# A change to a kernel

A Trainium2 kernel in raw Bass. Each change is traced through the code before it is run; then its result is given, and at the end why.

## The inputs

From the reference program:

~~~python
kernel_name = 'mk_prb_d2_jaxref_r8_92b0a2'
~~~

The reference program's inputs, by name, type and shape:

~~~text
L0_attn_x: float32 [1, 2048, 128]
L0_attn_norm_weight: float32 [128]
L0_attn_Wk: float32 [64, 128]
L0_attn_Wv: float32 [128, 128]
L0_attn_Wq: float32 [64, 128]
L0_attn_eta: float32 [64]
L0_attn_Wout: float32 [128, 128]
L0_ffn_w_gate: float32 [128, 16]
L0_ffn_w_noise: float32 [128, 16]
L0_ffn_W1: float32 [16, 128, 256]
L0_ffn_b1: float32 [16, 256]
L0_ffn_W2: float32 [16, 256, 128]
L0_ffn_b2: float32 [16, 128]
L1_attn_wq: float32 [1, 128, 128]
L1_attn_wk: float32 [1, 128, 128]
L1_attn_wv: float32 [1, 128, 128]
L1_attn_wo: float32 [128, 128]
L1_ffn_w1_w: float32 [512, 128]
L1_ffn_w1_s: float32 [512]
L1_ffn_w2_w: float32 [512, 128]
L1_ffn_w2_s: float32 [512]
L1_ffn_h1_w: float32 [512, 512]
L1_ffn_h1_s: float32 [512]
L1_ffn_h2_w: float32 [512, 512]
L1_ffn_h2_s: float32 [512]
L1_ffn_w3_w: float32 [128, 512]
L1_ffn_w3_s: float32 [128]
~~~

## The kernel

This version passes the check below. Parts that the changes do not touch are left out, as marked.

~~~python
from contextlib import ExitStack
import numpy as np
import concourse.bass as bass
from concourse import mybir
ALU = mybir.AluOpType
ACT = mybir.ActivationFunctionType
AX = mybir.AxisListType
F32 = mybir.dt.float32
I32 = mybir.dt.int32
F16 = mybir.dt.float16
P = 128
T, D = 2048, 128
NT = T // P
F = 64
HALF = 16
S = T // HALF
L = 2 * HALF
W = S - 1
SH = S // 2 + 1
N = float(F * D)
BANK = 512
EPS_LN, EPS_RMS, ETA_MIN = 1e-5, 1e-6, 1e-6
EXPERT = 1
EH = 256
HID = 512
TOLERANCE = 2.0 ** -12
HT4 = HID // P
ROT = 64
ZC = 256
LOW = 2.0 ** 11
LIMIT = 2.0 ** 15
C_ID, C_CAUSAL, C_ONES, C_END = 0, 128, 256, 384
RW = L + 2
R_N, R_0, R_CD, R_D, R_G, R_T, R_Q, R_B, R_R, R_E, R_X = range(L, L + 11)
R_Z = R_R + (R_R - R_D)
R_END = R_Z + 1
SCAN = R_X - R_N + 1
EO_STEP = 25
def shape_constants():
    c = np.zeros((P, C_END), np.float32)
    i = np.arange(P)
    c[:, C_ID:C_ID + P] = np.eye(P)
    c[:, C_CAUSAL:C_CAUSAL + P] = np.where(i[None, :] > i[:, None], -1e30, 0.0)
    c[:, C_ONES:C_ONES + P] = 1.0
    return c
class Order:
    def __init__(self, engine, semaphore):
        self.engine, self.semaphore, self.n, self.offset = engine, semaphore, 0, 0
    def did(self, instruction):
        instruction.then_inc(self.semaphore, 1)
        self.n += 1
        return self.n
    def need(self, n):
        self.engine.wait_ge(self.semaphore, n + self.offset)
def program(nc, a, out):
    with ExitStack() as ctx:
        def sb(name, shape, dt=F32):
            return ctx.enter_context(nc.sbuf_tensor(name, shape, dt))
        def sem(name):
            return ctx.enter_context(nc.semaphore(name))
        x = sb("x", [P, NT, D])
        xn = sb("xn", [P, NT, D])
        xT = sb("xT", [P, T])
        con = sb("con", [P, C_END])
# ... lines 65 to 75 left out
        b2e = sb("b2e", [P, D])
        st = sb("st", [P, NT, 6])
        mv = sb("mv", [P, NT, 2])
        lnt = sb("lnt", [P, 7, NT])
        mxb = sb("mxb", [P, 40])
        rsums = sb("rsums", [P, 40])
        small = sb("small", [P, 40])
        arena = sb("arena", [P, 45000])
        at = [0]
        def take(n):
            at[0] += n
            return arena[:, at[0] - n:at[0]]
# ... lines 88 to 92 left out
        HT = take(2 * T).rearrange("p (h t) -> p h t", h=2)
        cosT, sinT = arena[:, a_tab:a_tab + T], arena[:, a_tab + T:a_tab + 2 * T]
        a_blocks = at[0]
        KU = take(SH * 2 * L).rearrange("p (c t i) -> p c t i", c=SH, t=2)
        UXf = take(SH * 2 * (HALF + 1))
        UX = UXf.rearrange("p (c h j) -> p c h j", c=SH, h=2)
        VT = take(T + HALF)
        VX = take(S * (HALF + 1)).rearrange("p (s j) -> p s j", s=S)
        xrT = take(T)
        KE = take(SH * HALF)
        QT, QE = take(T // 2), xT[:, 0:T // 2]
        XR = arena[:, at[0]:at[0] + T].rearrange("p (n d) -> p n d", n=NT)
        Gf = take((HALF + 1) * S)
        G = Gf.rearrange("p (j s) -> p j s", j=HALF + 1)
        CC = take(6 * (L + 1) * L)[0:W].rearrange("p (q j t) -> p q j t", q=6, j=L + 1)
        GG = take(L * L)[0:W].rearrange("p (j t) -> p j t", j=L)
        VC = take(L * L)[0:W].rearrange("p (j l) -> p j l", j=L)
# ... lines 110 to 112 left out
        ST = STf.rearrange("p (r t) -> p r t", t=RW)
        lane = take(12 * L)[0:W].rearrange("p (r t) -> p r t", t=L)
        VB, MM, KD, FD, M2, MR, MZ, DVS, VJJ, SB, T0, T1 = range(12)
        SG = take(L * SCAN)[0:W].rearrange("p (j k) -> p j k", k=SCAN)
        WS = take(L * SCAN)[0:W].rearrange("p (j k) -> p j k", k=SCAN)
        HG = take((L + 1) * 3)[0:W].rearrange("p (j k) -> p j k", k=3)
        S3 = take(L * 3)[0:W].rearrange("p (j k) -> p j k", k=3)
        SQ = take(L)[0:W]
# ... lines 121 to 126 left out
        VW, WSUM = (take(D)[0:L] for _ in range(2))
        MW = take(D)
        a_oj = at[0]
        OJf = take(sum(n * n for n in range(L - 1)))
        OJ, o_ = [], 0
        for j in range(L - 2):
# ... lines 133 to 135 left out
        KF = OJf[0:F, 0:T]
        MS, MQ, DIAG = OJf[0:F, 2 * T:2 * T + D], OJf[0:F, 2 * T + D:2 * T + 2 * D], OJf[:, 2 * T + 2 * D:2 * T + 3 * D]
        MT = OJf[:, 2 * T + 3 * D:2 * T + 3 * D + F]
# ... lines 139 to 142 left out
        def second(n):
            b_at[0] += n
            return arena[:, b_at[0] - n:b_at[0]]
# ... lines 146 to 149 left out
        qT1, kT1 = second(T), second(T)
        V1 = second(T).rearrange("p (n e) -> p n e", n=NT)
        hAf, hBf = second(HT4 * T), second(HT4 * T)
        hAH, hAL, hBH, hBL = (h[:, i * HT4 * T // 2:(i + 1) * HT4 * T // 2].bitcast(F16).rearrange("p (m t) -> p m t", m=HT4)
                              for h in (hAf, hBf) for i in range(2))
        Pr = [second(T) for _ in range(2)]
        PT = [second(T), xn[:, :, :].rearrange("p n d -> p (n d)")]
        assert max(b_at[0], at[0]) <= 45000, (b_at, at)
        TURN = [hBf[:, T * c:T * c + 2 * BANK].rearrange("p (k t) -> p k t", k=2) for c in range(2)]
        xd = hBf[:, T + 2 * BANK:T + 3 * BANK]
        h1S, h2S = (hBf[:, c:c + HT4 * HID].rearrange("p (k o) -> p k o", k=HT4) for c in (2 * T, 0))
        WC = [hBf[:, T + HID * i:T + HID * (i + 1)] for i in range(4)]
        gate_ = [hBf[:, 3 * T + ZC * i:3 * T + ZC * (i + 1)] for i in range(8)]
        TH, ZA, ZG, zd = gate_[0:3], gate_[3:6] + [second(ZC) for _ in range(3)], gate_[6], gate_[7]
        NZ = len(ZA)
        FP, RP = ([q[:, BANK * i:BANK * (i + 1)] for i in range(4)] for q in (qT1, kT1))
        fin, ysc = V1, Pr[0]
        def weights_of(i):
            return (w1T, w2T, w3T.rearrange("p m e -> p (m e)"))[i] if i < 3 else (h1S, h2S)[(i - 3) // 4][:, (i - 3) % 4, :]
        h1G, h2G = (q.rearrange("p (k o) -> p k o", k=HT4) for q in (qT1, kT1))
        gA, gB, gC, gz = (hAf[:, T * i:T * (i + 1)].rearrange("p (m t) -> p m t", m=HT4) for i in range(4))
# ... lines 171 to 175 left out
        PS = ctx.enter_context(nc.psum_tensor("PS", [P, 8, BANK], F32))
# ... lines 177 to 201 left out
            sem(n) for n in ("rows_ready", "sum_done", "sq_rows_ready", "sq_done", "var_s_ready", "sd_s_ready"))
        gmt_done, gmt_act, gmw_done, gmw_act = (sem(n) for n in ("gmt_done", "gmt_act", "gmw_done", "gmw_act"))
        tab_in, small_in, h_in = sem("tab_in"), sem("small_in"), [sem(f"h_in{i}") for i in range(2)]
        var2_ready, sd2_ready, shift_ready, xn2_act, xn2_dve, xt2_done, xt2_act = (
            sem(n) for n in ("var2_ready", "sd2_ready", "shift_ready", "xn2_act", "xn2_dve", "xt2_done", "xt2_act"))
        wvo_done, wvo_act, turn_done, skip_done, skip_act, rope_dve, turned_dve, turned_pool = (
            sem(n) for n in ("wvo_done", "wvo_act", "turn_done", "skip_done", "skip_act", "rope_dve", "turned_dve", "turned_pool"))
        v1_done, v1_act = sem("v1_done"), sem("v1_act")
        s_done, bias_ready, p_ready, pt_done, pt_act, pv_done, pv_read = (
            sem(n) for n in ("s_done", "bias_ready", "p_ready", "pt_done", "pt_act", "pv_done", "pv_read"))
        z_done, tanh_ready, hA_ready = sem("z_done"), sem("tanh_ready"), sem("hA_ready")
        g1_done, g1_act, g2_done, g2_act, y_done, out_ready = (
            sem(n) for n in ("g1_done", "g1_act", "g2_done", "g2_act", "y_done", "out_ready"))
        scales_ready = sem("scales_ready")
        w16_ready, xh_act, xl_ready, gate_high, gate_low, wsq_act, wc_ready, tern_ready, rest_ready, low_ready, pool2_order = (
            sem(n) for n in ("w16_ready", "xh_act", "xl_ready", "gate_high", "gate_low", "wsq_act", "wc_ready", "tern_ready", "rest_ready", "low_ready", "pool2_order"))
        sums_ready, sums_done, reach_ready, fits_ready, fits_done, fits_set = (sem(n) for n in ("sums_ready", "sums_done", "reach_ready", "fits_ready", "fits_done", "fits_set"))
        gw_in, gz_done, gt_ready, ga_ready, gh_done, gb_ready, gy_done, gy_read, net_order = (
            sem(n) for n in ("gw_in", "gz_done", "gt_ready", "ga_ready", "gh_done", "gb_ready", "gy_done", "gy_read", "net_order"))
        out_sem, out_again = sem("out_sem"), sem("out_again")
        def bank(b, rows=P, cols=BANK):
            return PS[0:rows, b, 0:cols]
        def groups_of(t):
            before = sum((u + 4) // 4 for u in range(t))
            return [(before + k, c, min(4, t + 1 - c)) for k, c in enumerate(range(0, t + 1, 4))]
        NU = HT4 * T // ZC
        counts = [3] * 8 + [2] * 4 + [0] * 5
        GATE_TILE = [list(range(sum(counts[:t]), sum(counts[:t + 1]))) for t in range(NT + 1)]
        GATE_BANK = [(6, 3, 2)[k] for n in counts for k in range(n)]
        GATE_AFTER = [max([w for w in range(u) if GATE_BANK[w] == GATE_BANK[u]], default=None) for u in range(NU)]
        assert len(GATE_BANK) == NU
        V_RUNS = [(b, s0, min(26, S - s0)) for b, s0 in zip((7, 2, 3, 5, 6), range(0, S, 26))]
        KU_RUNS = [(b, c0, min(15, SH - c0)) for b, c0 in zip((4, 7, 0, 1, 2), range(0, SH, 15))]
        K2 = BANK // HALF
        BLOCKS = [(slice(0, HALF), slice(0, L)), (slice(HALF, L), slice(HALF, L))]
        LANE_RUNS = [(0, 5, 0), (5, 5, 0), (10, 5, 0), (15, 2, 0), (17, 5, 1), (22, 5, 1), (27, 5, 1), (32, 1, 1)]
        block = ctx.enter_context(nc.Block())
        x_dram = a["L0_attn_x"].rearrange("b (n p) d -> p (b n) d", p=P)
        out_dram = out.rearrange("b (n p) d -> p (b n) d", p=P)
        @block.sync
        def _(sp):
            for c in range(4):
                sp.dma_start(x[:, 4 * c:4 * c + 4, :], x_dram[:, 4 * c:4 * c + 4, :]).then_inc(x_in[c], 16)
            sp.dma_start(normw[:], a["L0_attn_norm_weight"].rearrange("(d o) -> d o", o=1)).then_inc(early_in, 16)
            sp.dma_start(etac[0:F, :], a["L0_attn_eta"].rearrange("(d o) -> d o", o=1)).then_inc(eta_in, 16)
            sp.dma_start(etac[F:P, :], a["L0_attn_eta"].rearrange("(d o) -> d o", o=1)).then_inc(eta_in, 16)
            sp.dma_start(w1e[:], a["L0_ffn_W1"][EXPERT]).then_inc(moe_in, 16)
            sp.dma_start(w2e[:], a["L0_ffn_W2"][EXPERT].rearrange("(k p) o -> p k o", p=P)).then_inc(moe_in, 16)
            sp.dma_start(b1e[:], a["b1_by_partition"][EXPERT]).then_inc(moe_in, 16)
            sp.dma_start(b2e[:], a["L0_ffn_b2"][EXPERT:EXPERT + 1, :].broadcast_to([P, D])).then_inc(moe_in, 16)
            sp.dma_start(wqT[:], a["WqT"]).then_inc(late_in, 16)
            sp.dma_start(woutT[:], a["WoutT"]).then_inc(late_in, 16)
            for dst, n in ((wturn, "w_turn"), (wswap, "w_swap"), (wskip, "w_skip"), (wvT2, "wv_T"), (wo, "L1_attn_wo"), (w1T, "w1_T"), (w2T, "w2_T"),
                           (w3T, "w3_T"), (s1, "s1"), (s2, "s2"), (sh1, "sh1"), (sh2, "sh2")):
                sp.dma_start(dst, a[n]).then_inc(small_in, 16)
# ... lines 257 to 269 left out
        def general_path(engine, run):
            engine.wait_ge(flag_set, 1)
            agreed = engine.value_load(flag[0:1, 0:1], min_val=0, max_val=1)
            with engine.If(agreed == 0):
                run()
        def network_general_path(engine, run):
            engine.wait_ge(fits_set, 1)
            fit = engine.value_load(fits_flag[0:1, 0:1], min_val=0, max_val=1)
            with engine.If(fit == 0):
                run()
        @block.tensor
        def _(pe):
            mm, tr = nc.tensor.matmul, nc.tensor.transpose
            pe.wait_ge(early_in, 16 * 4)
            for n in range(NT):
                pe.wait_ge(xr_ready, n + 1)
                i = tr(PS[:, n // 4, (n % 4) * P:(n % 4 + 1) * P], XR[:, n, :], ident)
# ... lines 287 to 290 left out
            for b, c in enumerate(range(0, SH * HALF, BANK)):
                n = min(BANK, SH * HALF - c)
                for hf in range(2):
                    t0 = hf * (T - SH * HALF)
# ... lines 295 to 297 left out
                if b != 1:
                    i.then_inc(k_done, 1)
            for ch in range(4):
                mm(bank(ch), wvT[:, :], xrT[:, ch * BANK:(ch + 1) * BANK], start=True, stop=True).then_inc(v_done, 1)
            pe.wait_ge(late_in, 32)
            pe.wait_ge(vt_ready, 2)
            for hf in range(2):
                for b in range(2):
                    ch = 2 * hf + b
                    i = mm(PS[64 * hf:64 * hf + F, b, :], wqT[:, :], xrT[:, ch * BANK:(ch + 1) * BANK], start=True, stop=True)
            i.then_inc(q_done, 1)
            pe.wait_ge(set_once, 17)
            def values_gram(r):
                b, s0, cnt = V_RUNS[r]
                pe.wait_ge(vt_ready, min((s0 + cnt) * HALF // BANK, 3) + 1)
                pe.wait_ge(vx_ready, (s0 + cnt - 1) * HALF // BANK + 1)
                if r >= 1:
                    pe.wait_ge(vt_ready, 4)
                if r >= 3:
                    pe.wait_ge(k_ready, 2)
                for s in range(s0, s0 + cnt):
                    i = mm(PS[0:L, b, (s - s0) * (HALF + 1):(s - s0 + 1) * (HALF + 1)], VT[:, HALF * s:HALF * s + L], VX[:, s, :], start=True, stop=True)
                i.then_inc(vgram_done, 1)
            def keys_gram(r):
                b, c0, cnt = KU_RUNS[r]
                pe.wait_ge(ku_ready, 3 if r < 2 else 6)
                pe.wait_ge(ku_act, 2 if r < 2 else 4)
                if r == 1:
                    pe.wait_ge(vgram_act, 1)
# ... lines 327 to 345 left out
            for b, (r0, cnt, behind) in enumerate(LANE_RUNS):
                for r in range(r0, r0 + cnt):
                    j = (HALF if r == 0 else r - 1) if not behind else r - 1 - HALF
                    i = tr(PS[0:W, b, (r - r0) * 3 * L:(r - r0 + 1) * 3 * L], G[0:3 * L, j, behind:behind + W], ident[0:3 * L, 0:3 * L])
                i.then_inc(lanes_done, 1)
            pe.wait_ge(xn_ready, NT)
            for n in range(NT):
                if n % 4 == 0:
                    pe.wait_ge(lanes_act, n // 4 + 1)
# ... lines 355 to 367 left out
            for h in range(2):
                for ch in range(4):
                    mm(bank((4, 0)[h] + ch), w1e[:, h * P:(h + 1) * P], xT[:, ch * BANK:(ch + 1) * BANK], start=True, stop=True).then_inc(eh_done, 1)
            pe.wait_ge(small_in, 16 * 13)
            pe.wait_ge(eh_act, 8)
            mm(PS[:, 7, 0:D], wvT2, wo, start=True, stop=True).then_inc(wvo_done, 1)
            pe.wait_ge(w_ready, EO_STEP)
            for n in range(NT):
                for h in range(2):
                    i = mm(PS[:, n // 4, (n % 4) * P:(n % 4 + 1) * P], HT[:, h, n * P:(n + 1) * P], w2e[:, h, :], start=(h == 0 and n % 4 == 0), stop=False)
# ... lines 378 to 408 left out
            pe.wait_ge(q_ready, 1)
            for n in range(NT):
                h0 = F * (n // (NT // 2))
                i = mm(PS[:, n // 4, (n % 4) * P:(n % 4 + 1) * P], QT[h0:h0 + F, n % (NT // 2) * P:(n % (NT // 2) + 1) * P], MW[h0:h0 + F, :], start=False, stop=(n % 4 == 3))
                if n % 4 == 3:
                    i.then_inc(ao_done, 1)
            def normed(c):
                b = 4 * ((c + 1) % 2)
                pe.wait_ge(xn2_act, 2 * c + 2)
                pe.wait_ge(xn2_dve, 2 * c + 2)
                if c >= 2:
                    pe.wait_ge(xt2_act, c - 1)
                for n in range(4 * c, 4 * c + 4):
                    i = tr(PS[:, b, (n % 4) * P:(n % 4 + 1) * P], xn[:, n, :], ident)
                i.then_inc(xt2_done, 1)
            def projected(c):
                b = 4 * ((c + 1) % 2)
                xc = xT[:, c * BANK:(c + 1) * BANK]
                pe.wait_ge(xt2_act, c + 1)
                if c >= 2:
                    pe.wait_ge(rope_dve, 2 * c - 2)
                    pe.wait_ge(skip_act, 2 * c - 2)
                mm(bank(b + 2), wturn, xc, start=True, stop=True).then_inc(turn_done, 1)
                mm(bank(b + 3), wswap, xc, start=True, stop=True).then_inc(turn_done, 1)
                mm(bank(b + 1), wskip, xc, start=True, stop=True).then_inc(skip_done, 1)
            def values(c):
                b = (4, 0, 5, 1)[c]
                pe.wait_ge(*((xt2_act, c + 3) if c < 2 else (skip_act, 2 * c + 2)))
                for n in range(4 * c, 4 * c + 4):
                    i = mm(PS[:, b, (n % 4) * P:(n % 4 + 1) * P], xT[:, n * P:(n + 1) * P], WVO, start=True, stop=True)
                i.then_inc(v1_done, 1)
# ... lines 440 to 446 left out
            for c in range(4):
                values(c)
            def gated(u):
                m, c = u % HT4, u // HT4
                if GATE_AFTER[u] is not None:
                    pe.wait_ge(hA_ready, GATE_AFTER[u] + 1)
                if u == 0:
                    pe.wait_ge(w16_ready, 4)
                if u % (2 * HT4) == 0:
                    pe.wait_ge(xl_ready, u // (2 * HT4) + 1)
                for k, (wH, wL) in enumerate(((w1H, w1L), (w2H, w2L))):
                    z = PS[:, GATE_BANK[u], k * ZC:(k + 1) * ZC]
                    mm(z, wH[:, m * P:(m + 1) * P], xH[:, c * ZC:(c + 1) * ZC], start=True, stop=False)
                    i = mm(z, wL[:, m * P:(m + 1) * P], xL[:, c * ZC:(c + 1) * ZC], start=False, stop=True)
                i.then_inc(z_done, 1)
            def scores(t):
                if t % 4 == 0:
# ... lines 464 to 466 left out
                    pe.wait_ge(v1_act, max(t // 4 + 1, 2))
                before = groups_of(t - 1) if t else []
                for k, (gi, c, cnt) in enumerate(groups_of(t)):
                    if k == len(before) and k:
                        pe.wait_ge(hA_ready, max([u for u in range(NU) if GATE_BANK[u] == k], default=-1) + 1)
                    if k < len(before):
                        pe.wait_ge(p_ready, before[k][0] + 1)
                    last = c + 4 > t
# ... lines 475 to 478 left out
            def turn_round(t, gi, c, cnt):
                pe.wait_ge(p_ready, gi + 1)
                if gi >= 2:
                    pe.wait_ge(pt_act, gi - 1)
                for b in range(c, c + cnt):
                    i = tr(PS[:, 4 + gi % 2, (b - c) * P:(b - c + 1) * P], Pr[t % 2][:, b * P:(b + 1) * P], ident)
                i.then_inc(pt_done, 1)
            def weighted(t, gi, c, cnt):
                pe.wait_ge(pt_act, gi + 1)
                if c == 0:
                    (pe.wait_ge(pv_read, t) if t else pe.wait_ge(reach_ready, 2))
                for b in range(c, c + cnt):
                    i = mm(PS[:, 7, (t % 4) * D:(t % 4 + 1) * D], PT[t % 2][:, b * P:(b + 1) * P], V1[:, b, :], start=(b == 0), stop=(b == t))
                if c + cnt > t:
                    i.then_inc(pv_done, 1)
            for t in range(NT + 1):
                if t < NT:
                    scores(t)
                groups = groups_of(t - 1) if t else []
                for g in groups[0:2]:
                    turn_round(t - 1, *g)
                if t < NT:
                    if t == 0:
                        pe.wait_ge(skip_act, 8)
                        pe.wait_ge(rope_dve, 8)
                        pe.wait_ge(v1_act, 4)
                        pe.wait_ge(sums_ready, 2)
                        mm(PS[:, 7, 0:2], ones, sums, start=True, stop=True).then_inc(sums_done, 1)
                for u in GATE_TILE[t]:
                    gated(u)
                for k, g in enumerate(groups):
                    weighted(t - 1, *g)
                    if k + 2 < len(groups):
                        turn_round(t - 1, *groups[k + 2])
            pe.wait_ge(w16_ready, 2 * 11)
            pe.wait_ge(gate_low, NU)
            pe.wait_ge(pv_read, NT)
            for layer, (wH, wL, sH, sL, done, read) in enumerate(((h1H, h1L, hAH, hAL, g1_done, g1_act), (h2H, h2L, hBH, hBL, g2_done, g2_act))):
                for ch in range(4):
                    cols = slice(ch * BANK, (ch + 1) * BANK)
                    if layer:
                        pe.wait_ge(low_ready, 4 * ch + 4)
                    for m in range(HT4):
                        u = 4 * ch + m
                        if u >= 8:
                            pe.wait_ge(read, u - 7)
                        elif layer:
                            pe.wait_ge(g1_act, 8 + u + 1)
                        for k in range(HT4):
                            mm(bank(u % 8), wH[:, k, m * P:(m + 1) * P], sH[:, k, cols], start=(k == 0), stop=False)
                            i = mm(bank(u % 8), wL[:, k, m * P:(m + 1) * P], sL[:, k, cols], start=False, stop=(k == HT4 - 1))
                        i.then_inc(done, 1)
            for n in range(NT):
                if n % 4 == 0:
                    pe.wait_ge(low_ready, 16 + n + 4)
                    if n == 0:
                        pe.wait_ge(g2_act, 12)
                if n == 12:
                    pe.wait_ge(fits_ready, 1)
                    mm(PS[0:1, 7, 0:1], fits, con[:, C_ONES:C_ONES + 1], start=True, stop=True).then_inc(fits_done, 1)
                y = PS[:, n // 4, (n % 4) * P:(n % 4 + 1) * P]
                for k in range(HT4):
                    mm(y, hAH[:, k, n * P:(n + 1) * P], w3H[:, k, :], start=(k == 0), stop=False)
                    i = mm(y, hAL[:, k, n * P:(n + 1) * P], w3L[:, k, :], start=False, stop=(k == HT4 - 1))
                if n % 4 == 3:
                    i.then_inc(y_done, 1)
            def network():
                pe.wait_ge(gw_in, 32)
                pe.wait_ge(out_ready, 4)
                with pe.Fori(0, 4) as c:
# ... lines 549 to 552 left out
                    for b0, w, src in ((0, h1G, gA), (4, h2G, gB)):
                        (pe.wait_ge(ga_ready, c * HT4 + HT4) if b0 == 0 else pe.wait_ge(gb_ready, c * 2 * HT4 + HT4))
                        for m in range(HT4):
                            for k in range(HT4):
# ... lines 557 to 566 left out
        def _(act):
# ... lines 568 to 596 left out
            def values_gram(r):
                b, s0, cnt = V_RUNS[r]
                act.wait_ge(vgram_done, r + 1)
                f(G[2 * L:3 * L, :, s0:s0 + cnt].rearrange("p j s -> p s j"), PS[0:L, b, 0:cnt * (HALF + 1)].rearrange("p (s j) -> p s j", s=cnt),
                  ACT.Copy).then_inc(vgram_act, 1)
            def keys_gram(r):
                b, c0, cnt = KU_RUNS[r]
                act.wait_ge(gram_done, r + 1)
                for h in range(2):
                    first, end = max(c0, h), min(c0 + cnt, SH - 1 + h)
                    i = f(G[0:2 * L, :, first + h * (S - SH):end + h * (S - SH)].rearrange("p j s -> p s j"),
                          PS[0:2 * L, b, 0:cnt * 2 * (HALF + 1)].rearrange("p (c h j) -> p c h j", c=cnt, h=2)[:, first - c0:end - c0, h, :], ACT.Copy)
                i.then_inc(gram_act, 1)
            act.wait_ge(xrt_done, 4)
# ... lines 611 to 618 left out
            for b, (r0, cnt, behind) in enumerate(LANE_RUNS):
                act.wait_ge(lanes_done, b + 1)
                src = PS[0:W, b, 0:cnt * 3 * L].rearrange("p (j q t) -> p q j t", q=3, t=L)
                if behind:
                    i = f(CC[:, 0:3, r0:r0 + cnt, HALF:L], src[:, :, :, 0:HALF], ACT.Copy)
                else:
                    i = f(CC[:, 0:3, r0:r0 + cnt, :], src, ACT.Copy)
                i.then_inc(lanes_act, 1)
            act.wait_ge(q_ready, 1)
            for ch in range(4):
                act.wait_ge(xnt_done, ch + 1)
                f(xT[:, ch * BANK:(ch + 1) * BANK], bank(ch), ACT.Copy).then_inc(xnt_act, 1)
            act.wait_ge(last_done, 1)
            f(U32, PS[0:L, 7, 0:F], ACT.Copy).then_inc(last_act, 1)
# ... lines 633 to 637 left out
            for h in range(2):
                for ch in range(4):
                    act.wait_ge(eh_done, 4 * h + ch + 1)
                    f(HT[:, h, ch * BANK:(ch + 1) * BANK], bank((4, 0)[h] + ch), ACT.Relu, bias=b1e[:, h:h + 1]).then_inc(eh_act, 1)
            act.wait_ge(b_ready, 1)
            f(lane[:, SB, :], lane[:, T0, :], ACT.Sqrt).then_inc(sb_ready, 1)
# ... lines 644 to 655 left out
            def general():
                with act.Fori(0, T) as t:
                    act.wait_ge(ss_done, t + 1)
                    f(sp_, PS[:, 6, 0:1], ACT.Sqrt).then_inc(s_ready, 1)
                    act.wait_ge(var_s_ready, t + 1)
                    f(sd, var, ACT.Sqrt).then_inc(sd_s_ready, 1)
                act.wait_ge(gmt_done, 1)
                f(MT, PS[:, 4, 0:F], ACT.Copy).then_inc(gmt_act, 1)
                act.wait_ge(gmw_done, 1)
                for h0 in (0, F):
                    f(MW[h0:h0 + F, :], PS[0:F, 7, 0:D], ACT.Copy).then_inc(gmw_act, 1)
            general_path(act, general)
            def deviations(h):
                half = slice(8 * h, 8 * h + 8)
                act.wait_ge(var2_ready, h + 1)
                f(lnt[:, 1, half], lnt[:, 0, half], ACT.Sqrt).then_inc(sd2_ready, 1)
            def normed(c):
                for n in range(4 * c, 4 * c + 2):
                    f(xn[:, n, :], x[:, n, :], ACT.Identity, scale=lnt[:, 1, n:n + 1], bias=lnt[:, 6, n:n + 1]).then_inc(xn2_act, 1)
            def transposed(c):
                act.wait_ge(xt2_done, c + 1)
                f(xT[:, c * BANK:(c + 1) * BANK], bank(4 * ((c + 1) % 2)), ACT.Copy).then_inc(xt2_act, 1)
            def high(c):
                f(xH[:, c * BANK:(c + 1) * BANK], xT[:, c * BANK:(c + 1) * BANK], ACT.Copy).then_inc(xh_act, 1)
# ... lines 680 to 700 left out
            for c in range(4):
                act.wait_ge(v1_done, c + 1)
                f(V1[:, 4 * c:4 * c + 4, :].rearrange("p n d -> p (n d)"), bank((4, 0, 5, 1)[c]), ACT.Copy).then_inc(v1_act, 1)
            def tanh(u):
                act.wait_ge(z_done, u + 1)
                if u == 0:
                    act.wait_ge(scales_ready, 2)
                if u >= 3:
                    act.wait_ge(hA_ready, u - 2)
                f(TH[u % 3], PS[:, GATE_BANK[u], 0:ZC], ACT.Tanh, scale=s1h[:, u % HT4:u % HT4 + 1]).then_inc(tanh_ready, 1)
            def weights(i):
                if i in (3, 7):
                    act.wait_ge(h_in[(i - 3) // 4], 16)
                if i == 0:
                    act.wait_ge(turned_dve, 4)
                    act.wait_ge(turned_pool, 4)
                    act.wait_ge(xl_ready, 4)
                if i >= 4:
                    act.wait_ge(tern_ready, i - 3)
                w = weights_of(i)
                f(WC[i % 4], w, ACT.Square).then_inc(wsq_act, 1)
                if i >= 2:
                    k = (i - 3) % 4
                    wH, wL = (q.rearrange("p m e -> p (m e)") for q in (w3H, w3L)) if i == 2 else (
                        q[:, k, :] for q in ((h1H, h1L), (h2H, h2L))[(i - 3) // 4])
                    f(wH, w, ACT.Copy).then_inc(w16_ready, 1)
                    f(wL, w, ACT.Copy, scale=1.0 / LOW).then_inc(w16_ready, 1)
            def turned_back(t):
                for gi, c, cnt in groups_of(t):
                    act.wait_ge(pt_done, gi + 1)
                    f(PT[t % 2][:, c * P:(c + cnt) * P], PS[:, 4 + gi % 2, 0:cnt * P], ACT.Copy).then_inc(pt_act, 1)
                    yield
            for t in range(NT + 1):
                copies = turned_back(t - 1) if t else iter(())
                next(copies, None)
                next(copies, None)
                for u in GATE_TILE[t]:
                    tanh(u)
                if t < NT:
                    if t >= 2:
                        act.wait_ge(pv_done, t - 1)
                    act.wait_ge(bias_ready, t + 1)
                    for k, (gi, c, cnt) in enumerate(groups_of(t)):
                        if k >= 2:
                            next(copies, None)
                        f(Pr[t % 2][:, c * P:(c + cnt) * P], PS[:, k, 0:cnt * P], ACT.Exp,
                          scale=1.0 / D, bias=nbs[:, t:t + 1], accum_out=rsums[:, gi:gi + 1]).then_inc(p_ready, 1)
                for _ in copies:
                    pass
                if 0 <= t - 3 < 11:
                    weights(t - 3)
            for layer, (s_, done, read) in enumerate(((sh1, g1_done, g1_act), (sh2, g2_done, g2_act))):
                for u in range(4 * HT4):
                    piece = 4 * HT4 * layer + u
                    act.wait_ge(done, u + 1)
                    high = (hBH, hAH)[layer][:, u % HT4, u // HT4 * BANK:(u // HT4 + 1) * BANK]
                    if piece >= 4:
                        act.wait_ge(rest_ready, piece - 3)
                    f(FP[u % 4], bank(u % 8), ACT.Gelu, scale=s_[:, u % HT4:u % HT4 + 1])
                    f(high, bank(u % 8), ACT.Gelu, scale=s_[:, u % HT4:u % HT4 + 1]).then_inc(read, 1)
            def network():
                with act.Fori(0, 4) as c:
                    for m in range(HT4):
                        act.wait_ge(gz_done, c * HT4 + m + 1)
                        f(gT[:, m, :], bank(m), ACT.Tanh, scale=s1h[:, m:m + 1]).then_inc(gt_ready, 1)
                    for i, (b0, dst, s_) in enumerate(((0, gB, sh1), (4, gC, sh2))):
                        for m in range(HT4):
                            act.wait_ge(gh_done, c * 2 * HT4 + i * HT4 + m + 1)
                            f(dst[:, m, :], bank(b0 + m), ACT.Gelu, scale=s_[:, m:m + 1]).then_inc(gb_ready, 1)
            network_general_path(act, network)
        @block.gpsimd
        def _(pool):
            tt = nc.gpsimd.tensor_tensor
            o = Order(pool, pool_order)
            nc.gpsimd.memset(VX[:, :, HALF:HALF + 1], 1.0).then_inc(set_once, 1)
            nc.gpsimd.memset(VT[:, T:T + HALF], 0.0).then_inc(set_once, 1)
# ... lines 777 to 787 left out
            nc.gpsimd.memset(ST[:, R_X, 1:2], -EPS_LN).then_inc(set_once, 1)
            for ch in range(4):
                pool.wait_ge(vt_ready, ch + 1)
                nc.gpsimd.tensor_copy(VX[:, 32 * ch:32 * ch + 32, 0:HALF], VT[:, ch * BANK:(ch + 1) * BANK].rearrange("p (s i) -> p s i", i=HALF)).then_inc(vx_ready, 1)
            pool.wait_ge(qphi_act, 2)
            tt(QT, QT, QE, ALU.add).then_inc(q_ready, 1)
# ... lines 794 to 804 left out
            xf, xnf = x[:, :, :].rearrange("p n d -> p (n d)"), xn[:, :, :].rearrange("p n d -> p (n d)")
            pool.wait_ge(xn_ready, NT)
            n = o.did(tt(xf, xf, xnf, ALU.add))
            o.need(n)
            tt(x[:, :, :], x[:, :, :], b2e[:, :].unsqueeze(1).broadcast_to([P, NT, D]), ALU.add).then_inc(xres_ready, 1)
            o2 = Order(pool, pool2_order)
            def low_part(low, value, high, rest, cols):
                o2.need(o2.did(tt(rest, value, high, ALU.subtract)))
                return tt(low, rest, low_scale.broadcast_to([P, cols]), ALU.mult)
            o2.need(o2.did(nc.gpsimd.memset(low_scale, LOW)))
            pool.wait_ge(small_in, 16 * 13)
            pool.wait_ge(x1_ready, 4)
            for wH, wL, w in ((w1H, w1L, w1T), (w2H, w2L, w2T)):
                nc.gpsimd.tensor_copy(wH, w).then_inc(w16_ready, 1)
                nc.gpsimd.tensor_scalar(wL, w, 1.0 / LOW, None, ALU.mult).then_inc(w16_ready, 1)
            for c in range(4):
                cols = slice(c * BANK, (c + 1) * BANK)
                pool.wait_ge(rope_dve, 2 * c + 2)
                (pool.wait_ge(xl_ready, c) if c else pool.wait_ge(w16_ready, 4))
                tt(kT1[ROT:P, cols], TURN[c % 2][ROT:P, 0, :], TURN[c % 2][ROT:P, 1, :], ALU.add).then_inc(turned_pool, 1)
                pool.wait_ge(xh_act, c + 1)
                pool.wait_ge(turned_pool, c + 1)
                low_part(xL[:, cols], xT[:, cols], xH[:, cols], xd, BANK).then_inc(xl_ready, 1)
            def gate_parts(u):
                m, c = u % HT4, u // HT4
                cols = slice(c * ZC, (c + 1) * ZC)
                pool.wait_ge(gate_high, u + 1)
                if u:
                    pool.wait_ge(gate_low, u)
                low_part(hAL[:, m, cols], ZA[u % NZ], hAH[:, m, cols], zd, ZC).then_inc(gate_low, 1)
            def weights(i):
                pool.wait_ge(wsq_act, i + 1)
                o2.need(o2.did(tt(WC[i % 4], WC[i % 4], weights_of(i), ALU.mult)))
                tt(WC[i % 4], WC[i % 4], weights_of(i), ALU.subtract).then_inc(wc_ready, 1)
            for t in range(NT):
                for u in GATE_TILE[t]:
                    gate_parts(u)
                if 0 <= t - 4 < 11:
                    weights(t - 4)
            def network():
                pool.wait_ge(y_done, 4)
                pool.dma_start(h1G, a["h1_T"]).then_inc(gw_in, 16)
                pool.dma_start(h2G, a["h2_T"]).then_inc(gw_in, 16)
                pool.wait_ge(gy_read, 4)
                pool.wait_ge(out_sem, 64)
                pool.dma_start(out_dram, fin).then_inc(out_again, 16)
                pool.wait_ge(out_again, 16)
            network_general_path(pool, network)
        @block.vector
        def _(dve):
            v = nc.vector
            o = Order(dve, dve_order)
            did, need = o.did, o.need
            R = [lane[:, i, :] for i in range(12)]
            def last():
                need(o.n)
            def statistics(h):
                for n in range(8 * h, 8 * h + 8):
                    if n % 4 == 0:
                        dve.wait_ge(x_in[n // 4], 16)
                    did(v.bn_stats(st[:, n, :], x[:, n, :]))
                last()
                for n in range(8 * h, 8 * h + 8):
                    did(v.bn_aggr(mv[:, n, :], st[:, n, :]))
                last()
                did(v.tensor_scalar(lnt[:, 0, 8 * h:8 * h + 8], mv[:, 8 * h:8 * h + 8, 1], EPS_LN, None, ALU.add))
                v.tensor_scalar(lnt[:, 1, 8 * h:8 * h + 8], mv[:, 8 * h:8 * h + 8, 1], 1.0 + EPS_RMS, EPS_RMS * EPS_LN, ALU.mult, ALU.add).then_inc(var_ready, 1)
            def rms_normed(h):
                dve.wait_ge(sd_ready, h + 1)
                did(v.reciprocal(lnt[:, 0:2, 8 * h:8 * h + 8], lnt[:, 0:2, 8 * h:8 * h + 8]))
                last()
                for n in range(8 * h, 8 * h + 8):
                    v.tensor_scalar(XR[:, n, :], x[:, n, :], mv[:, n, 0:1], lnt[:, 1, n:n + 1], ALU.subtract, ALU.mult).then_inc(xr_ready, 1)
# ... lines 878 to 894 left out
            dve.wait_ge(set_once, 17)
            def values(ch):
                dve.wait_ge(v_done, ch + 1)
                v.tensor_copy(VT[:, ch * BANK:(ch + 1) * BANK], bank(ch)).then_inc(vt_ready, 1)
            def keys(h):
                c0, c1, d0 = ((0, K2, 0), (K2, SH, K2 - 1))[h]
                z = PS[:, 4:7, :].rearrange("p b c -> p (b c)")[:, c0 * HALF:c1 * HALF].rearrange("p (c i) -> p c i", i=HALF)
                dve.wait_ge(kphi_act, h + 1)
                v.scalar_tensor_tensor(out=KU[:, c0:c1, 0, 0:HALF], in0=z, scalar=0.0, in1=KE[:, c0 * HALF:c1 * HALF].rearrange("p (c i) -> p c i", i=HALF),
                                       op0=ALU.max, op1=ALU.add).then_inc(k_ready, 1)
                dve.wait_ge(k_ready, h + 1)
                v.tensor_copy(KU[:, d0:c1 - 1, 0, HALF:L], KU[:, d0 + 1:c1, 0, 0:HALF]).then_inc(ku_ready, 1)
                for hf in range(2):
                    h0 = slice(F * hf, F * hf + F)
                    v.tensor_scalar(UX[h0, c0:c1, hf, 0:HALF], KU[h0, c0:c1, 0, 0:HALF], etac[h0, 0:1], None, ALU.mult).then_inc(ku_ready, 1)
# ... lines 910 to 914 left out
            keys(1)
            for n in range(NT):
                v.tensor_scalar(xn[:, n, :], x[:, n, :], mv[:, n, 0:1], lnt[:, 0, n:n + 1], ALU.subtract, ALU.mult).then_inc(xn_ready, 1)
            dve.wait_ge(xrt_done, 4)
# ... lines 919 to 927 left out
            KAP, FUS, Dv = (CC[:, q, 0, :] for q in range(3))
            def diagonal(m, first=0, right=0):
                return m.rearrange("p j t -> p (j t)")[:, first * (L + 1) + right:L * L - right * L:L + 1]
            def rows_of(r, js, ts):
                return R[r][:, js].unsqueeze(2).broadcast_to([W, js.stop - js.start, ts.stop - ts.start])
            def columns_of(r, js, ts):
                return r[:, ts].unsqueeze(1).broadcast_to([W, js.stop - js.start, ts.stop - ts.start])
# ... lines 935 to 944 left out
            v.tensor_scalar(R[MM], R[FD], 1.0 / N, None, ALU.mult).then_inc(mrow_ready, 1)
            did(v.tensor_scalar(R[MZ], R[FD], float(np.sqrt(2.0 * D)) / N, None, ALU.mult))
            for js, ts in BLOCKS:
                did(v.tensor_tensor(tmpA[:, js, ts], rows_of(DVS, js, ts), columns_of(R[VB], js, ts), ALU.mult))
            last()
            for js, ts in BLOCKS:
                v.scalar_tensor_tensor(out=VC[:, js, ts], in0=V[:, js, ts], scalar=2.0, in1=tmpA[:, js, ts], op0=ALU.mult, op1=ALU.subtract).then_inc(vc_ready, 1)
            v.tensor_scalar(R[DVS], R[DVS], float(np.sqrt(2.0 / D)), None, ALU.mult).then_inc(rows_set, 1)
            did(v.tensor_tensor(R[T0], diagonal(bT), diagonal(V), ALU.mult))
            did(v.tensor_tensor(R[T1], R[FD], R[FD], ALU.mult))
# ... lines 955 to 1100 left out
            def first_block(b):
                xb = x[:, 4 * b:4 * b + 4, :].rearrange("p n d -> p (n d)")
                dve.wait_ge(ao_done, b + 1)
                v.tensor_tensor(xb, xb, bank(b), ALU.add).then_inc(x1_ready, 1)
            def statistics(b):
                dve.wait_ge(x1_ready, b + 1)
                for n in range(4 * b, 4 * b + 4):
                    did(v.bn_stats(st[:, n, :], x[:, n, :]))
            def variances(h):
                need(o2.n)
                for n in range(8 * h, 8 * h + 8):
                    did(v.bn_aggr(mv[:, n, :], st[:, n, :]))
                need(o2.n)
                v.tensor_scalar(lnt[:, 0, 8 * h:8 * h + 8], mv[:, 8 * h:8 * h + 8, 1], EPS_LN, None, ALU.add).then_inc(var2_ready, 1)
            def shifts(h):
                half = slice(8 * h, 8 * h + 8)
                dve.wait_ge(sd2_ready, h + 1)
                need(did(v.reciprocal(lnt[:, 1, half], lnt[:, 1, half])))
                v.scalar_tensor_tensor(out=lnt[:, 6, half], in0=mv[:, half, 0], scalar=-1.0, in1=lnt[:, 1, half], op0=ALU.mult, op1=ALU.mult).then_inc(shift_ready, 1)
            def normed(c):
                for n in range(4 * c + 2, 4 * c + 4):
                    v.tensor_scalar(xn[:, n, :], x[:, n, :], mv[:, n, 0:1], lnt[:, 1, n:n + 1], ALU.subtract, ALU.mult).then_inc(xn2_dve, 1)
# ... lines 1123 to 1145 left out
            for c in range(4):
# ... lines 1147 to 1156 left out
                v.tensor_tensor(qT1[ROT:P, cols], TURN[c % 2][0:ROT, 0, :], TURN[c % 2][0:ROT, 1, :], ALU.add).then_inc(turned_dve, 1)
            def gate(u):
                m, c = u % HT4, u // HT4
                dve.wait_ge(tanh_ready, u + 1)
                if u:
                    dve.wait_ge(hA_ready, u)
                if u >= NZ:
                    dve.wait_ge(gate_low, u - NZ + 1)
                need(did(v.scalar_tensor_tensor(out=ZG, in0=TH[u % 3], scalar=1.0, in1=PS[:, GATE_BANK[u], 0:ZC], op0=ALU.add, op1=ALU.mult)))
                v.scalar_tensor_tensor(out=ZA[u % NZ], in0=PS[:, GATE_BANK[u], ZC:2 * ZC], scalar=s12[:, m:m + 1], in1=ZG,
                                       op0=ALU.mult, op1=ALU.mult).then_inc(hA_ready, 1)
                dve.wait_ge(hA_ready, u + 1)
                v.tensor_copy(hAH[:, m, c * ZC:(c + 1) * ZC], ZA[u % NZ]).then_inc(gate_high, 1)
            for t in range(NT + 1):
                if t < NT:
                    groups = groups_of(t)
                    for k, (gi, c, cnt) in enumerate(groups):
                        dve.wait_ge(s_done, gi + 1)
                        i = did(v.tensor_reduce(mxb[:, gi:gi + 1], PS[:, k, 0:cnt * P], AX.X, ALU.max))
                    need(i)
                    g0, g1 = groups[0][0], groups[-1][0]
                    top = mxb[:, g0:g1 + 1]
                    if g1 > g0:
                        need(did(v.tensor_reduce(mxs[:, t:t + 1], top, AX.X, ALU.max)))
                        top = mxs[:, t:t + 1]
                    v.tensor_scalar(nbs[:, t:t + 1], top, -1.0 / D, None, ALU.mult).then_inc(bias_ready, 1)
                if t == 0:
                    dve.wait_ge(sums_done, 1)
                    v.tensor_scalar(reach[:, 0:1], PS[:, 7, 0:1], float(D * D), None, ALU.mult).then_inc(reach_ready, 1)
                    dve.wait_ge(reach_ready, 1)
                    v.tensor_tensor(reach[:, 1:2], reach[:, 0:1], PS[:, 7, 1:2], ALU.mult).then_inc(reach_ready, 1)
                for u in GATE_TILE[t]:
                    gate(u)
                if t:
                    g0, g1 = groups_of(t - 1)[0][0], groups_of(t - 1)[-1][0]
                    dve.wait_ge(p_ready, g1 + 1)
                    total = rsums[:, g0:g0 + 1]
                    if g1 > g0:
                        total = rsum[:, t - 1:t]
                        need(did(v.tensor_reduce(total, rsums[:, g0:g1 + 1], AX.X, ALU.add)))
                    need(did(v.reciprocal(rinv[:, t - 1:t], total)))
                    dve.wait_ge(pv_done, t)
                    v.scalar_tensor_tensor(out=x[:, t - 1, :], in0=PS[:, 7, ((t - 1) % 4) * D:((t - 1) % 4 + 1) * D], scalar=rinv[:, t - 1:t],
                                           in1=x[:, t - 1, :], op0=ALU.mult, op1=ALU.add).then_inc(pv_read, 1)
                i = t - 5
                if 0 <= i < 11:
                    dve.wait_ge(wc_ready, i + 1)
                    v.tensor_reduce(tern[:, i:i + 1], WC[i % 4], AX.X, ALU.max, apply_absolute_value=True).then_inc(tern_ready, 1)
            dve.wait_ge(reach_ready, 2)
            did(v.tensor_scalar(ends[:, 0:HT4], s12a, float(D * D), None, ALU.mult))
            did(v.tensor_scalar(ends[:, HT4:2 * HT4], sh1, reach[:, 0:1], None, ALU.mult))
            i = did(v.tensor_scalar(ends[:, 2 * HT4:3 * HT4], sh2, reach[:, 1:2], None, ALU.mult))
            need(i)
            need(did(v.tensor_reduce(top_, ends, AX.X, ALU.max, apply_absolute_value=True)))
            did(v.tensor_scalar(ends_ok, top_, LIMIT, None, ALU.is_le))
            dve.wait_ge(tern_ready, 11)
            need(did(v.tensor_reduce(tmax, tern, AX.X, ALU.max)))
            v.scalar_tensor_tensor(out=fits, in0=tmax, scalar=0.0, in1=ends_ok, op0=ALU.is_le, op1=ALU.mult).then_inc(fits_ready, 1)
            for piece in range(2 * 4 * HT4):
                ch, m = piece // HT4 % 4, piece % HT4
                high = (hBH, hAH)[piece // (4 * HT4)][:, m, ch * BANK:(ch + 1) * BANK]
                dve.wait_ge((g1_act, g2_act)[piece // (4 * HT4)], piece % (4 * HT4) + 1)
                if piece >= 4:
                    dve.wait_ge(low_ready, piece - 3)
                v.tensor_tensor(RP[m], FP[m], high, ALU.subtract).then_inc(rest_ready, 1)
                dve.wait_ge(rest_ready, piece + 1)
                v.tensor_scalar((hBL, hAL)[piece // (4 * HT4)][:, m, ch * BANK:(ch + 1) * BANK], RP[m], LOW, None, ALU.mult).then_inc(low_ready, 1)
            for b in range(4):
                if b == 3:
                    dve.wait_ge(fits_done, 1)
                    v.tensor_scalar(fits_flag[:, :], PS[0:1, 7, 0:1], P - 0.5, None, ALU.is_ge).then_inc(fits_set, 1)
# ... lines 1228 to 1249 left out
INPUTS = ["L0_attn_x", "L0_attn_norm_weight", "L0_attn_eta", "L0_ffn_W1", "L0_ffn_W2", "L0_ffn_b2", "L1_attn_wo", "L1_ffn_w3_s"]
TRANSPOSED = {"WkT": "L0_attn_Wk", "WvT": "L0_attn_Wv", "WqT": "L0_attn_Wq", "WoutT": "L0_attn_Wout", "w1_T": "L1_ffn_w1_w", "w2_T": "L1_ffn_w2_w"}
BY_PARTITION = {"s1": "L1_ffn_w1_s", "s2": "L1_ffn_w2_s", "sh1": "L1_ffn_h1_s", "sh2": "L1_ffn_h2_s"}
def rotary_tables():
    freqs = np.power(np.float32(10000.0), -np.arange(ROT // 2, dtype=np.float32) / np.float32(ROT // 2))
    angle = (np.arange(T, dtype=np.float32)[None, :] * freqs[:, None]).astype(np.float32)
    cos, sin = np.cos(angle).astype(np.float32), np.sin(angle).astype(np.float32)
    return np.concatenate([cos] * 4), np.concatenate([-sin, sin] * 2)
def kernel(**inputs):
    import concourse.bacc as bacc
    from concourse.bass_utils import run_bass_kernel_spmd
    nc = bacc.Bacc("TRN2", target_bir_lowering=False, num_devices=1)
    given = {n: np.asarray(v) for n, v in inputs.items()}
    arrays = {n: given[n] for n in INPUTS}
    arrays.update({n: given[m].T for n, m in TRANSPOSED.items()})
    arrays.update({n: given[m].reshape(-1, P).T for n, m in BY_PARTITION.items()})
    arrays["b1_by_partition"] = given["L0_ffn_b1"].reshape(-1, 2, P).transpose(0, 2, 1)
    for n, m in (("h1_T", "L1_ffn_h1_w"), ("h2_T", "L1_ffn_h2_w"), ("w3_T", "L1_ffn_w3_w")):
        arrays[n] = given[m].T.reshape(HT4, P, -1).transpose(1, 0, 2)
    dims = np.arange(P)
    for n, cols in (("w_turn", dims[:ROT]), ("w_swap", np.roll(dims[:ROT], ROT // 2)), ("w_skip", dims[ROT:])):
        arrays[n] = np.concatenate([given["L1_attn_wq"][0][:, cols], given["L1_attn_wk"][0][:, cols]], axis=1)
    arrays["wv_T"] = given["L1_attn_wv"][0].T
    arrays["shape_constants"] = shape_constants()
    arrays["cos"], arrays["sin"] = rotary_tables()
    arrays = {n: np.ascontiguousarray(v) for n, v in arrays.items()}
    aps = {n: nc.dram_tensor(n, v.shape, mybir.dt.from_np(v.dtype), kind="ExternalInput").ap() for n, v in arrays.items()}
    out = nc.dram_tensor("out", (1, T, D), F32, kind="ExternalOutput").ap()
# ... lines 1278 to 1280 left out
~~~

## The check

Each version is built for the chip and then run in the instruction-level simulator with its race detector on. The run must end, and the outputs must be finite and agree with the reference within bounds. A version can fail by a data race, a semaphore race, a deadlock, NaN or inf, wrong values, a read of memory that it has not written, or a refusal by the build. The simulator fills memory that was never written with NaN and refuses most reads of bytes that still belong to an earlier tile.

## Change 1, to the kernel above

~~~diff
--- before.py
+++ after.py
@@ -225,9 +225,12 @@
             before = sum((u + 4) // 4 for u in range(t))
             return [(before + k, c, min(4, t + 1 - c)) for k, c in enumerate(range(0, t + 1, 4))]
         NU = HT4 * T // ZC
-        counts = [3] * 8 + [2] * 4 + [0] * 5
-        GATE_TILE = [list(range(sum(counts[:t]), sum(counts[:t + 1]))) for t in range(NT + 1)]
-        GATE_BANK = [(6, 3, 2)[k] for n in counts for k in range(n)]
+        counts = [1] * 2 + [2] * 2 + [3] * 4 + [2] * 7 + [0]
+        first = np.cumsum([0] + counts)
+        banks = [(6, 3, 2)] * 8 + [(6, 3)] * 4 + [(6,)] * 4
+        GATE_EARLY = [range(first[t], first[t] + min(counts[t], len(banks[t]))) for t in range(NT)] + [()]
+        GATE_LATE = [range(GATE_EARLY[t].stop, first[t + 1]) for t in range(NT)] + [()]
+        GATE_BANK = [banks[t][k % len(banks[t])] for t in range(NT) for k in range(counts[t])]
         GATE_AFTER = [max([w for w in range(u) if GATE_BANK[w] == GATE_BANK[u]], default=None) for u in range(NU)]
         assert len(GATE_BANK) == NU
         V_RUNS = [(b, s0, min(26, S - s0)) for b, s0 in zip((7, 2, 3, 5, 6), range(0, S, 26))]
@@ -504,20 +507,20 @@
                         pe.wait_ge(v1_act, 4)
                         pe.wait_ge(sums_ready, 2)
                         mm(PS[:, 7, 0:2], ones, sums, start=True, stop=True).then_inc(sums_done, 1)
-                for u in GATE_TILE[t]:
+                for u in GATE_EARLY[t]:
                     gated(u)
                 for k, g in enumerate(groups):
                     weighted(t - 1, *g)
                     if k + 2 < len(groups):
                         turn_round(t - 1, *groups[k + 2])
+                for u in GATE_LATE[t]:
+                    gated(u)
             pe.wait_ge(w16_ready, 2 * 11)
-            pe.wait_ge(gate_low, NU)
             pe.wait_ge(pv_read, NT)
             for layer, (wH, wL, sH, sL, done, read) in enumerate(((h1H, h1L, hAH, hAL, g1_done, g1_act), (h2H, h2L, hBH, hBL, g2_done, g2_act))):
                 for ch in range(4):
                     cols = slice(ch * BANK, (ch + 1) * BANK)
-                    if layer:
-                        pe.wait_ge(low_ready, 4 * ch + 4)
+                    (pe.wait_ge(low_ready, 4 * ch + 4) if layer else pe.wait_ge(gate_low, NU // 4 * (ch + 1)))
                     for m in range(HT4):
                         u = 4 * ch + m
                         if u >= 8:
@@ -734,7 +737,7 @@
                 copies = turned_back(t - 1) if t else iter(())
                 next(copies, None)
                 next(copies, None)
-                for u in GATE_TILE[t]:
+                for u in GATE_EARLY[t]:
                     tanh(u)
                 if t < NT:
                     if t >= 2:
@@ -747,6 +750,8 @@
                           scale=1.0 / D, bias=nbs[:, t:t + 1], accum_out=rsums[:, gi:gi + 1]).then_inc(p_ready, 1)
                 for _ in copies:
                     pass
+                for u in GATE_LATE[t]:
+                    tanh(u)
                 if 0 <= t - 3 < 11:
                     weights(t - 3)
             for layer, (s_, done, read) in enumerate(((sh1, g1_done, g1_act), (sh2, g2_done, g2_act))):
@@ -837,7 +842,7 @@
                 o2.need(o2.did(tt(WC[i % 4], WC[i % 4], weights_of(i), ALU.mult)))
                 tt(WC[i % 4], WC[i % 4], weights_of(i), ALU.subtract).then_inc(wc_ready, 1)
             for t in range(NT):
-                for u in GATE_TILE[t]:
+                for u in (*GATE_EARLY[t], *GATE_LATE[t]):
                     gate_parts(u)
                 if 0 <= t - 4 < 11:
                     weights(t - 4)
@@ -1185,7 +1190,7 @@
                     v.tensor_scalar(reach[:, 0:1], PS[:, 7, 0:1], float(D * D), None, ALU.mult).then_inc(reach_ready, 1)
                     dve.wait_ge(reach_ready, 1)
                     v.tensor_tensor(reach[:, 1:2], reach[:, 0:1], PS[:, 7, 1:2], ALU.mult).then_inc(reach_ready, 1)
-                for u in GATE_TILE[t]:
+                for u in GATE_EARLY[t]:
                     gate(u)
                 if t:
                     g0, g1 = groups_of(t - 1)[0][0], groups_of(t - 1)[-1][0]
@@ -1198,6 +1203,8 @@
                     dve.wait_ge(pv_done, t)
                     v.scalar_tensor_tensor(out=x[:, t - 1, :], in0=PS[:, 7, ((t - 1) % 4) * D:((t - 1) % 4 + 1) * D], scalar=rinv[:, t - 1:t],
                                            in1=x[:, t - 1, :], op0=ALU.mult, op1=ALU.add).then_inc(pv_read, 1)
+                for u in GATE_LATE[t]:
+                    gate(u)
                 i = t - 5
                 if 0 <= i < 11:
                     dve.wait_ge(wc_ready, i + 1)
~~~

### Trace

1. The hunks in the diff's order.
   - Tables: `counts` becomes `[1]*2+[2]*2+[3]*4+[2]*7+[0]`. `GATE_TILE` splits into `GATE_EARLY` and `GATE_LATE`, and `GATE_BANK` is drawn from `banks[t]` (PSUM banks 6, 3, 2).
   - PE: early gates stay in place and late gates follow `weighted`. The single `pe.wait_ge(gate_low, NU)` becomes `gate_low, NU // 4 * (ch + 1)` per chunk of layer 0.
   - ACT: `tanh` for early gates stays, and late ones follow the exps and the copies.
   - Pool: `gate_parts` runs early then late, before `weights(t - 4)`.
   - DVE: early gates stay, and late gates follow the `pv_read` instruction.

2. Tables by hand. `NU` = 4*2048/256 = 32. The counts are 1,1,2,2,3,3,3,3,2,2,2,2,2,2,2,0: sixteen entries, sum 2+4+12+14 = 32. `first` has 17 entries and ends at 32.
   - Early: t=0 u0; t=1 u1; t=2 u2-3; t=3 u4-5; t=4..7 u6-17; t=8..11 u18-25; t=12 u26; t=13 u28; t=14 u30; t=15 none.
   - Late: u27, u29, u31 at t=12, 13, 14.
   - `range` turns numpy integers into plain ones through their index, and `.stop` exists for every t<16. Entry 16 is `()` in both lists, which suits the loops over `range(NT + 1)`. `len(GATE_BANK) == NU` holds.

   Every printed use of `GATE_TILE` is replaced. The new `first` meets only locals or parameters of that name in the printed inner functions.

3. Do gates and scores meet in a PSUM bank? Scores of tile t use banks 0..t//4. Banks 6, 3, 2 serve gates for t<8, then 6, 3 for t=8..11, then 6 alone.
   - At t=8, `if k == len(before) and k` fires with k=2. The last u in bank 2 is 17, so PE waits for `hA_ready` 18.
   - At t=12, k=3 and the last u in bank 3 is 25, so the wait is 26.
   - At t=4, k=1 and no gate uses bank 1, so the wait is 0.

   `hA_ready` is raised by the second `scalar_tensor_tensor`, the last read of the gate's bank, after `tanh_ready` was waited for. Rounds use banks 4 and 5, weighted sums bank 7. No overlap there.

4. Reuse among gates: `GATE_AFTER` is recomputed. `GATE_AFTER[1]` = 0 and u1 waits 1. `GATE_AFTER[26]` = 24, `[27]` = 26, `[28]` = 27, `[31]` = 30. Each waits `GATE_AFTER[u] + 1`, so the earlier gate's ACT and DVE reads are over. `TH[u % 3]` is guarded by `act.wait_ge(hA_ready, u - 2)`, and `ZA[u % NZ]` by `gate_low, u - NZ + 1`. All of them go by u, and every engine still walks u upward, early then late. First gate at t=0: bank 6 follows the waits `skip_act, 8` and `rope_dve, 8`, which remain before `gated(0)`; banks 3 and 2 come later on the same queue.

5. Can the late gates form a cycle? Tile 12 in full.
   - PE: scores(12), two turns of tile 11, gated(26), weighted(11) with the remaining turn, gated(27) waiting `hA_ready` 27.
   - ACT: two copies, tanh(26), exps of 12 mixed with the third copy, then tanh(27), then weights(9).
   - DVE: maxima of 12 and `bias_ready` 13, gate(26), the `pv_done` 12 wait, `pv_read`, gate(27), then tern 7.

   ACT's exps need `bias_ready` 13, raised before gate(26). Of tile 12's work, gate(26) waits only for tanh(26), ahead of the exps. `pv_done` 12 needs weighted(11), which needs copies ACT makes without gate(27). Gate(27) needs tanh(27), which needs gated(27), which needs gate(26). Acyclic.

   At t=13, scores(13) needs exps of 12, issued before tanh(27). gated(28) waits `hA_ready` 28, and DVE reaches gate(27) after weighted(11), already behind PE. Good.

6. Pool and the weights. Pool's tile 12 does gate_parts 26 and 27, then weights(8), which needs `wsq_act` 9 from ACT's t=11. DVE's tern 8 at t=13 needs `wc_ready` 9 from Pool's t=12, whose gates DVE finished at t=12. ACT's weights(9) at t=12 waits `tern_ready` 6, given at DVE's t=10. Last trip: Pool's t=14 does gate_parts 30, 31, then weights(10), and DVE's t=15 waits `wc_ready` 11. No circular wait.

7. The weakened wait, operands first. Layer 0 chunk ch reads columns 512*ch to 512*ch+511 of `hAH` and `hAL`. Gate columns are 256 wide, so gates 8ch..8ch+7 fill them. The waits are 8, 16, 24, 32. `gate_low` rises in order because `pool.wait_ge(gate_low, u)` precedes each part, and each part waited for `gate_high`, which covers `hAH`. Operands are complete.

8. PSUM under the weakened wait: u=6 of layer 0 writes bank 6 after only `gate_low` 16. Is gate 31's read over? `pe.wait_ge(pv_read, NT)` stands ahead. The sixteenth `pv_read` comes at DVE's t=16, after gate(31) at t=14, and inside gate(31) stands `dve.wait_ge(hA_ready, u + 1)`, so both bank reads and the tanh are finished. That line closes it.

9. Overlay under the weakened wait: `hBL` lies on `hBf[2T:4T]`, piece (m, ch) at 2T + 1024m + 256ch. m=2 gives `gate_[ch]`; m=3 gives `gate_[4+ch]`. So (m=3, ch=0) covers `gate_[4]` = `ZA[1]`, and 31 % 6 = 1: Pool's last part reads exactly that buffer, while PE only waited `gate_low` 8 for ch=0. Can DVE write while Pool reads? Pool's subtraction is waited for by `o2.need(o2.did(tt(rest, ...)))`. After it on Pool comes weights(10), whose `wc_ready` 11 DVE waits for at t=15, before any piece. `pv_read` 16 also follows that wait. Ordered by semaphores.

10. The other overlays. `zd` = `gate_[7]` is (m=3, ch=3), written after `g1_act` 16, which descends from PE's wait of `gate_low` 32, so the final multiply that reads `zd` is done. `ZA[0]` is (m=2, ch=3), also after 32. `ZA[2]` at ch=1 last served u=26; gate_parts(31) waited `gate_low` 31 before the subtraction of step 9. `TH` is read and `ZG` used by DVE, which waited on its own `hA_ready` 32.

    `hBH` over `WC` and `h2S`: Pool's weights are finished through `wc_ready` 11, then `pv_read` 16, before PE starts layer 0. The placement of `low_scale` is left out. No printed line shows it reused.

11. Layer 1 writes `hAH` and `hAL` only after `g2_done`, behind PE's ch=3 wait of 32, so Pool's writes and reads of those are over. New waits on `gate_low` meet increments of one engine in fixed order, so no semaphore ambiguity arises. No operand's shape, dtype or engine changes.

12. Weighing: the riskiest new access is DVE's write of `hBL` piece 3 over `ZA[1]` while gate_parts(31) may read it. `dve.wait_ge(wc_ready, i + 1)` at i=10, behind Pool's waited subtraction, closes it. Bank 6 is closed by `pv_read` 16. The arithmetic per gate is the same. The forecast is a pass, with residual doubt only in the left-out lines.

Verdict before the run: it passes the check (chance of passing: 88 in 100).

### Result

The version passed the check.

## Why change 1 passed

A near version failed with a data race:

~~~text
RaceCondition: Single-core race (core 0)
WRITE(arena) without proper synchronization with prior op READ(arena) which is Pool instruction #161, but this WRITE is only synchronized with Pool instructions through #158.
Prior Instruction I-2939 :  PL TensorTensor wait:S[gate_low]>=31 out=[dt.float32@arena_set+36504:[[45000, 128], [1, 256]]] in=[dt.float32@arena_set+35736:[[45000, 128], [1, 256]], dt.float16@arena_set+48688:[[90000, 128], [1, 256]]] op=AluOpType.subtract  update:S[pool2_order]++1
[cut]
~~~

From that version to this one:

~~~diff
--- before.py
+++ after.py
@@ -226,5 +226,5 @@
             return [(before + k, c, min(4, t + 1 - c)) for k, c in enumerate(range(0, t + 1, 4))]
         NU = HT4 * T // ZC
-        counts = [2] * 16
+        counts = [1] * 2 + [2] * 2 + [3] * 4 + [2] * 7 + [0]
         first = np.cumsum([0] + counts)
         banks = [(6, 3, 2)] * 8 + [(6, 3)] * 4 + [(6,)] * 4
~~~

The break was closest at `ZA[1]`, which is `gate_[4]`, the arena space of `hBL` piece m=3, ch=0. DVE writes that piece once `g1_act` reaches 4, and PE now waits only `gate_low` 8 for chunk 0. Gate 31 uses the same buffer, 31 % 6 = 1.

The rule is in the code. `dve.wait_ge(wc_ready, i + 1)` at i=10 waits for Pool's weights(10). With the passing counts, Pool's t=14 runs gate_parts 30 and 31 before that, and `o2.need(o2.did(tt(rest, value, high, ALU.subtract)))` holds Pool until the read ends.

`counts = [2] * 16` puts gates 30 and 31 at t=15, after weights(10) at t=14, so `wc_ready` 11 no longer covers them. The message agrees: the read waits `gate_low` 31, which is gate 31, and its input at 35736 lies 768 below its output at 36504, the distance from `gate_[4]` to `gate_[7]`. Synchronization ends at Pool #158, likely weights(10)'s last instruction; gate 30's two and then gate 31's subtraction give #161. The write is not printed; likely it is DVE's `hBL` piece 3. Before the change, `pe.wait_ge(gate_low, NU)` ordered them.

On a chip. No chip run of this version is shown, and a pass in the simulator leaves that open.

The trace in hindsight. Step 9 decided it: it named `ZA[1]` under `hBL` (m=3, ch=0), the early wait of 8, and weights(10) after gate_parts 31 as the closing order. Recounted: 3T + 1024 is `gate_[4]`, and `weights(t - 4)` gives 10 at t=14, as step 6 has it. The near version breaks exactly that order. Step 8's bank 6 and step 5's late-gate cycle are settled for this run by the pass. Step 10 left the placement of `low_scale` open, since its lines are not printed; the run showed no fault there in the simulator.

To carry over. When one wait for all of a stage is split per chunk, list the scratch buffers overlaid on the next stage's outputs and find, for the last user of each, another wait that still covers it. Recheck that cover whenever the schedule table moves the last items past the instruction whose semaphore gives it.
